# A change to a kernel

A Trainium2 kernel in raw Bass. Each change is traced through the code before it is run; then its result is given, and at the end why.

## The inputs

From the reference program:

~~~python
kernel_name = 'mk_seq_preln_d1_jaxref_r8_34f60e'
_drawn_inputs = setup_inputs
def setup_inputs(seed: int=0):
    np.random.seed(seed)
    _w = jnp.asarray
    def _L0_attn_setup():
        import jax, jax.numpy as jnp
        import numpy as np
        EPS = 1e-05
        NUM_HEADS = 16
        FEATURE_DIM = 16
        CHUNK = 64
        def _phi(x):
            f = x.shape[-1]
            return (x[..., :, None] * x[..., None, :]).reshape(*x.shape[:-1], f * f)
        key = jax.random.key(seed)
        ks = jax.random.split(key, 5)
        b, l, d = (4, 256, 128)
        h, f = (NUM_HEADS, FEATURE_DIM)
        hd = d // h
        scale = 0.02
        return {'hidden_states': jax.random.normal(ks[0], (b, l, d), jnp.float32), 'Wq': jax.random.normal(ks[1], (d, h * f), jnp.float32) * scale, 'Wk': jax.random.normal(ks[2], (d, h * f), jnp.float32) * scale, 'Wv': jax.random.normal(ks[3], (d, h * hd), jnp.float32) * scale, 'Wo': jax.random.normal(ks[4], (h * hd, d), jnp.float32) * scale}
    _L0_attn_in = _L0_attn_setup()
    def _L0_ffn_setup():
        import jax, jax.numpy as jnp
        import numpy as np
        B, S, D, E, K = (4, 256, 128, 8, 2)
        H = 4 * D
        key = jax.random.key(seed)
        ks = jax.random.split(key, 4)
        sc = lambda n: 1.0 / np.sqrt(n)
        return {'x': jax.random.normal(ks[0], (B, S, D), jnp.float32), 'gate_w': jax.random.normal(ks[1], (D, E), jnp.float32) * sc(D), 'gate_b': jnp.zeros((E,), jnp.float32), 'w1': jax.random.normal(ks[2], (E, D, H), jnp.float32) * sc(D), 'b1': jnp.zeros((E, H), jnp.float32), 'w2': jax.random.normal(ks[3], (E, H, D), jnp.float32) * sc(H), 'b2': jnp.zeros((E, D), jnp.float32)}
    _L0_ffn_in = _L0_ffn_setup()
    _d = {'L0_attn_hidden_states': _L0_attn_in['hidden_states'], 'L0_attn_Wq': _L0_attn_in['Wq'], 'L0_attn_Wk': _L0_attn_in['Wk'], 'L0_attn_Wv': _L0_attn_in['Wv'], 'L0_attn_Wo': _L0_attn_in['Wo'], 'L0_ffn_gate_w': _L0_ffn_in['gate_w'], 'L0_ffn_gate_b': _L0_ffn_in['gate_b'], 'L0_ffn_w1': _L0_ffn_in['w1'], 'L0_ffn_b1': _L0_ffn_in['b1'], 'L0_ffn_w2': _L0_ffn_in['w2'], 'L0_ffn_b2': _L0_ffn_in['b2']}
    _x0 = _d['L0_attn_hidden_states']
    _d['L0_attn_hidden_states'] = jax.random.normal(jax.random.fold_in(jax.random.key(seed), 1), (16, 256, 128), dtype=_x0.dtype)
    del _x0
    return _d
def setup_inputs(seed=0):
    import zlib
    import numpy as np
    out = dict(_drawn_inputs(seed))
    spreads = {'L0_ffn_gate_b': (0.0, 0.1), 'L0_ffn_b1': (0.0, 0.1), 'L0_ffn_b2': (0.0, 0.1)}
    factors = {}
    for name, (base, spread) in spreads.items():
        noise = np.random.default_rng([zlib.crc32(name.encode()), seed]).standard_normal(out[name].shape)
        drawn = base * np.exp(spread * noise) if base else spread * noise
        out[name] = jnp.asarray(drawn.astype(out[name].dtype))
    for name, factor in factors.items():
        out[name] = (out[name] * factor).astype(out[name].dtype)
    return out
~~~

## The kernel

This version passes the check below. Parts that the changes do not touch are left out, as marked.

~~~python
import numpy as np
import concourse.bass as bass
from concourse import mybir
from contextlib import ExitStack
class Turn:
    def __init__(self, n, lap, slot):
        self.n, self.lap, self.slot = n, lap, slot
def turn(offset, ring, total, lap=None):
    if lap is None:
        return Turn(offset, offset // ring, offset % ring) if 0 <= offset < total else None
    return Turn(lap * ring + offset, lap + offset // ring, offset % ring)
def after(engine, semaphore, count):
    if not (isinstance(count, int) and count <= 0):
        engine.wait_ge(semaphore, count)
def wait_apart(engine, semaphore, count, met):
    if not isinstance(count, int):
        count = engine.to_reg(count)
    engine.wait_ge(*met)
    engine.wait_ge(semaphore, count)
def attention_moe_kernel(nc, x, Wq, Wk, Wv, Wo, gate_w, gate_b, w1, b1, w2, b2, out):
    fp32 = mybir.dt.float32
    bf16 = mybir.dt.bfloat16
    i32 = mybir.dt.int32
    ALU = mybir.AluOpType
    ACT = mybir.ActivationFunctionType
    AX = mybir.AxisListType
    NB, L, D = x.shape
    P = 128
    NTK = L // P
    H, F, HD = 16, 16, 8
    E, _, FF = w1.shape
    FC = FF // P
    TOK = NB * L
    LN_EPS = 1e-5
    ATT_EPS = 1e-5
    TINY = 1e-30
    Q_SCALE = float(F) ** -0.5
    HG = P // F
    NG = H // HG
    PARTS = 3
    K_SLOTS = (0, 0, 0, 1, 1, 2)
    Q_SLOTS = (0, 1, 2, 0, 1, 0)
    SLOTS = len(K_SLOTS)
    KS = SLOTS * F
    GROUPS = 4
    GH = H // GROUPS
    STRIP = 32
    SUB = 16
    REGION = TOK + P
    ROWW = 2 * D + 4
    IDCOL = 2 * D
    NOWHERE = TOK
    TILES = TOK // P + E - 1
    RING = 4
    region = nc.dram_tensor("expert_rows", (E * REGION + P, ROWW), fp32, kind="Internal").ap()
    scratch = nc.dram_tensor("qk_parts", (2, 2, PARTS, H, F, L), bf16, kind="Internal").ap()
    ctx = ExitStack()
    with ctx:
        def sb(name, shape, dt=fp32):
            return ctx.enter_context(nc.sbuf_tensor(name, shape, dt))
        def sem(name):
            return ctx.enter_context(nc.semaphore(name))
# ... lines 63 to 68 left out
        w1_sb = sb("w1_sb", [P, E * FF])
        w2_sb = sb("w2_sb", [P, E * FC * D])
        b1_sb = sb("b1_sb", [P, E * FF])
        b2_sb = sb("b2_sb", [P, E * D])
        ident = sb("ident", [P, P])
        before = sb("before", [P, P], bf16)
# ... lines 75 to 93 left out
        parts = [[sb(f"parts{o}{i}", [P, PARTS, NG * L], bf16) for i in range(2)] for o in range(2)]
        rest = [sb(f"rest{o}", [P, NG * L]) for o in range(2)]
# ... lines 96 to 116 left out
        score = sb("score", [P, NTK, E])
# ... lines 118 to 144 left out
        xr = [sb(f"xr{i}", [P, ROWW]) for i in range(RING)]
        xwT = [sb(f"xwT{i}", [P, P]) for i in range(2)]
        hb = [sb(f"hb{i}", [P, FF]) for i in range(2)]
        hT = [sb(f"hT{i}", [P, FF]) for i in range(2)]
        x2b = [sb(f"x2b{i}", [P, D]) for i in range(2)]
        y_sb = [sb(f"y_sb{i}", [P, D]) for i in range(RING)]
        bank = [ctx.enter_context(nc.psum_tensor(f"bank{i}", [P, 512], fp32)) for i in range(8)]
        score_bank = bank[0:3]
        av_bank = bank[3:5]
# ... lines 154 to 158 left out
        attn_w = sem("attn_w")
        moe_w = sem("moe_w")
# ... lines 161 to 175 left out
        rest_ready = [sem("q_rest"), sem("k_rest")]
        mid_ready = [sem("q_mid"), sem("k_mid")]
        low_ready = [sem("q_low"), sem("k_low")]
        parts_out = [sem(f"parts_out{i}") for i in range(2)]
        stack_in = [sem(f"stack_in{i}") for i in range(2)]
        v_done = sem("v_done")
        v_ready = sem("v_ready")
# ... lines 183 to 189 left out
        o_ready = sem("o_ready")
# ... lines 191 to 200 left out
        x2nT_ready = sem("x2nT_ready")
# ... lines 202 to 216 left out
        xwt_done = sem("xwt_done")
# ... lines 218 to 223 left out
        x2b_ready = sem("x2b_ready")
        y_ready = sem("y_ready")
        y_out = [sem(f"y_out{i}") for i in range(RING)]
        ROUTE_STEPS = 15
        consts = (pool_const, 2)
        ATTN_WEIGHTS = 6 * 16
        MOE_WEIGHTS = 4 * 16
        PERIODS = NB + 4
        LOOP_FROM, LOOP_LAPS = 4, (NB - 6) // 2
        def periods(engine, period):
            def item_at(p, lap=None):
                return lambda lag, total=NB: turn(p - lag, 2, total, lap)
            for p in range(LOOP_FROM):
                period(item_at(p))
            with engine.Fori(0, LOOP_LAPS) as lap:
                for p in range(LOOP_FROM, LOOP_FROM + 2):
                    period(item_at(p, lap))
            for p in range(LOOP_FROM + 2 * LOOP_LAPS, PERIODS):
                period(item_at(p))
        def upto(count):
            return min(count, NB) if isinstance(count, int) else count
        def steps(engine, step):
            def item_at(s, lap=None):
                return lambda lag: turn(s - lag, RING, TILES, lap)
# ... lines 248 to 257 left out
        def _(sp):
# ... lines 259 to 266 left out
            def load_x(b):
                after(sp, xn_ready, b.n - 1)
                sp.dma_start(x_ln[b.slot][:, :, :], x_tiles(b)).then_inc(x_ln_in[b.slot], 16)
            def load_residual(b):
                after(sp, x2_ready, b.n - 1)
                sp.dma_start(x_res[b.slot][:, :, :], x_tiles(b)).then_inc(x_res_in[b.slot], 16)
            def x_tiles(b):
                return x[bass.ds(b.n, 1)].rearrange("a (j p) d -> p (a j) d", p=P)
# ... lines 275 to 281 left out
            for dst, src in ((wq_sb, Wq), (wk_sb, Wk), (wv_sb, Wv), (wo_sb, Wo), (gw_sb, gate_w)):
                if dst is wq_sb:
                    load_x(turn(0, 2, NB))
                sp.dma_start(dst[:, :], src).then_inc(attn_w, 16)
            sp.dma_start(gb_sb[:, :], gate_b.partition_broadcast(P)).then_inc(attn_w, 16)
            load_x(turn(1, 2, NB))
            def period(at):
                if (b := at(1)):
                    load_stacks(b)
                if (b := at(-2)):
                    load_x(b)
                if (b := at(2)):
                    load_residual(b)
                if (b := at(0)):
                    store_parts(b, 0)
                    store_parts(b, 1)
            periods(sp, period)
            sp.wait_ge(counts_ready, 1)
            sp.wait_ge(pool_const, 1)
            for e in range(E):
                n = sp.value_load(count_i[0:1, e:e + 1], min_val=0, max_val=TOK)
                sp.dma_start(region[bass.ds(n + e * REGION, P), :], pad_rows[:, :]).then_inc(pads_in, 16)
            for i in range(2):
                sp.wait_ge(rows_out[i], 16 * NTK * (NB // 2))
            sp.wait_ge(pads_in, 16 * (E + 1))
            sp.wait_ge(table_ready, 1)
            def load_tile(t):
                after(sp, y_out[t.slot], 16 * t.lap)
                at_row = sp.value_load(row_i[0:1, bass.ds(t.n, 1)], min_val=0, max_val=E * REGION)
                sp.dma_start(xr[t.slot][:, :], region[bass.ds(at_row, P), :]).then_inc(xr_in[t.slot], 16)
            with sp.Fori(0, TILES // RING) as lap:
                for s in range(RING):
                    load_tile(turn(s, RING, TILES, lap))
            for s in range(TILES // RING * RING, TILES):
                load_tile(turn(s, RING, TILES))
            for i in range(RING):
                sp.wait_ge(y_out[i], 16 * ((TILES - 1 - i) // RING + 1))
        @block.scalar
        def _(act):
            act.dma_start(w1_sb[:, :].rearrange("p (e n) -> p e n", e=E),
                          w1.rearrange("e d n -> d e n")).then_inc(moe_w, 16)
            act.dma_start(w2_sb[:, :].rearrange("p (e c n) -> p e c n", e=E, c=FC),
                          w2.rearrange("e (c f) n -> f e c n", c=FC)).then_inc(moe_w, 16)
            act.dma_start(b1_sb[:, :], b1.rearrange("e n -> (e n)").partition_broadcast(P)).then_inc(moe_w, 16)
            act.dma_start(b2_sb[:, :], b2.rearrange("e n -> (e n)").partition_broadcast(P)).then_inc(moe_w, 16)
            act.wait_ge(pool_const, 1)
            act.dma_start(region[E * REGION:E * REGION + P, :], pad_rows[:, :]).then_inc(pads_in, 16)
            def square(b, g):
                for k in range(3):
                    act.wait_ge(scored, 12 * b.n + 3 * g + k + 1)
                    if k == 0:
                        after(act, av_done, GROUPS * (b.n - 1) + g + 1)
                    nc.scalar.activation(scores[g][:, k, :, :].rearrange("p h t -> p (h t)"),
                                         score_bank[k][:, :], ACT.Square, scale=Q_SCALE).then_inc(squared, 1)
            def exponent(b):
                act.wait_ge(shifted_ready, b.n + 1)
                after(act, onehot_ready, b.n)
                nc.scalar.activation(expo[:, :, :], shifted[:, :, :], ACT.Exp).then_inc(expo_ready, 1)
            def copy_xnT(b):
                act.wait_ge(tn_done, b.n + 1)
                after(act, v_done, b.n - 1)
                nc.scalar.copy(xnT[b.slot][:, :], p6[:, 0:L]).then_inc(xnT_ready, 1)
            def high(b, o):
                act.wait_ge(proj_done[o], b.n + 1)
                after(act, parts_out[b.slot], 32 * b.lap)
                nc.scalar.copy(parts[o][b.slot][:, 0, :], (p6, p5)[o][:, :]).then_inc(high_ready[o], 1)
            def copy_u(b, g):
                act.wait_ge(av_done, GROUPS * b.n + 2 * g + 2)
                after(act, tu_done, b.n)
                nc.scalar.copy(u_sb[g][:, :], av_bank[g][:, 0:L]).then_inc(u_ready, 1)
            def copy_oT(b):
                act.wait_ge(to_done, b.n + 1)
                after(act, wo_done, b.n)
                nc.scalar.copy(oT[:, :], p7[:, 0:L]).then_inc(oT_ready, 1)
            def copy_x2nT(b):
                act.wait_ge(tx_done, b.n + 1)
                after(act, gate_done, b.n)
                nc.scalar.copy(x2nT[:, :], p6[:, 0:L]).then_inc(x2nT_ready, 1)
            def period(at):
                new, core, tail, route = at(0), at(2), at(3), at(4)
                if core:
                    square(core, 0)
                if route:
                    exponent(route)
                if new:
                    copy_xnT(new)
                if core:
                    square(core, 1)
                if tail:
                    copy_oT(tail)
                if new:
                    high(new, 0)
                if core:
                    square(core, 2)
                    copy_u(core, 0)
                if new:
                    high(new, 1)
                if core:
                    square(core, 3)
                if tail:
                    copy_x2nT(tail)
                if core:
                    copy_u(core, 1)
            periods(act, period)
            def step(at):
                if (t := at(1)):
                    act.wait_ge(ht_done, t.n + 1)
                    after(act, down_done, t.n - 1)
                    nc.scalar.activation(hT[t.slot % 2][:, :], hT_bank[t.slot % 2][:, :],
                                         ACT.Relu).then_inc(hT_ready, 1)
                if (t := at(-1)):
                    copy_xwT(t)
# ... lines 394 to 400 left out
        def _(pool):
# ... lines 402 to 423 left out
            def mask(b, g):
                for k, of in ((0, 1), (2, 3)):
                    wait_apart(pool, squared, 12 * b.n + 3 * g + of, consts)
                    nc.gpsimd.affine_select(out=scores[g][:, k, :, :], in_=scores[g][:, k, :, :],
                                            compare_op=ALU.is_ge, fill=0.0, base=0,
                                            pattern=[[0, GH], [1, P]], channel_multiplier=-1).then_inc(masked, 1)
            def reciprocal_root(b, mv, ve, rstd, stats, var, done):
                wait_apart(pool, stats, b.n + 1, consts)
                nc.gpsimd.tensor_scalar_add(ve[:, :], mv[:, :, 1], LN_EPS).then_inc(var, 1)
                pool.wait_ge(var, b.n + 1)
                nc.gpsimd.tensor_tensor(rstd[:, :], ve[:, :], minus_half[:, :], ALU.pow).then_inc(done, 1)
            def low(b, o):
                pool.wait_ge(mid_ready[o], b.n + 1)
                nc.gpsimd.tensor_tensor(parts[o][b.slot][:, 2, :], rest[o][:, :], parts[o][b.slot][:, 1, :],
                                        ALU.subtract).then_inc(low_ready[o], 1)
            def compare(b):
                pool.wait_ge(logit_ready, b.n + 1)
                after(pool, onehot_ready, b.n)
                for j in range(NTK):
                    last = nc.gpsimd.tensor_tensor(gap[:, j, :, :], logit[:, j, :].unsqueeze(1).broadcast_to([P, E, E]),
                                                   logit[:, j, :].unsqueeze(2).broadcast_to([P, E, E]), ALU.subtract)
                last.then_inc(gap_ready, 1)
            def scatter(b):
                wait_apart(pool, row_ready, b.n + 1, consts)
                for j in range(NTK):
                    nc.gpsimd.indirect_dma_start(
                        out=region, out_offset=bass.IndirectOffsetOnAxis(ap=slot_i[b.slot][:, j:j + 1], axis=0),
                        in_=row[b.slot][:, j, :], in_offset=None).then_inc(rows_out[b.slot], 16)
            def norm1(b):
                reciprocal_root(b, mv1, ve1, rstd1, ln1_stats, ln1_var, ln1_rstd)
            norm1(turn(0, 2, NB))
            def period(at):
                new, core, tail, route, ahead_ = at(0), at(2), at(3), at(4), at(-1)
                if core:
                    mask(core, 0)
                if route:
                    compare(route)
                if core:
                    mask(core, 1)
                if new:
                    low(new, 0)
                if core:
                    mask(core, 2)
                if tail:
                    reciprocal_root(tail, mv2, ve2, rstd2, ln2_stats, ln2_var, ln2_rstd)
                if new:
                    low(new, 1)
                if core:
                    mask(core, 3)
                if ahead_:
                    norm1(ahead_)
                if route:
                    scatter(route)
            periods(pool, period)
            pool.wait_ge(moe_w, MOE_WEIGHTS)
            pool.wait_ge(table_ready, 1)
            def add_bias(t):
                e = pool.value_load(expert_i[0:1, bass.ds(t.n, 1)], min_val=0, max_val=E - 1)
                pool.wait_ge(xr_in[t.slot], 16 * (t.lap + 1))
                after(pool, y_ready, t.n - 1)
                nc.gpsimd.tensor_tensor(x2b[t.slot % 2][:, :], xr[t.slot][:, D:2 * D],
                                        b2_sb[:, bass.ds(e * D, D)], ALU.add).then_inc(x2b_ready, 1)
            def scatter_out(t):
                wait_apart(pool, y_ready, t.n + 1, consts)
                nc.gpsimd.indirect_dma_start(
                    out=out.rearrange("b l d -> (b l) d"),
                    out_offset=bass.IndirectOffsetOnAxis(ap=xr[t.slot][:, IDCOL:IDCOL + 1].bitcast(i32), axis=0),
                    in_=y_sb[t.slot][:, :], in_offset=None,
                    bounds_check=TOK - 1, oob_is_err=False).then_inc(y_out[t.slot], 16)
            def step(at):
                if (t := at(0)):
                    add_bias(t)
                if (t := at(2)):
                    scatter_out(t)
            steps(pool, step)
        @block.vector
        def _(dve):
# ... lines 501 to 516 left out
            def norm1_stats(b):
                dve.wait_ge(x_ln_in[b.slot], 16 * (b.lap + 1))
                norm_stats(b, x_ln[b.slot], stats1, mv1, ln1_step, ln1_stats)
            def norm1_apply(b):
                dve.wait_ge(ln1_rstd, b.n + 1)
                after(dve, tn_done, b.n)
                for j in range(NTK):
                    ins = nc.vector.tensor_scalar(xn[:, j, :], x_ln[b.slot][:, j, :], mv1[:, j, 0:1],
                                                  rstd1[:, j:j + 1], ALU.subtract, ALU.mult)
                ins.then_inc(xn_ready, 1)
            def split(b, o):
                dve.wait_ge(high_ready[o], b.n + 1)
                after(dve, low_ready[o], b.n)
                nc.vector.tensor_tensor(rest[o][:, :], (p6, p5)[o][:, :], parts[o][b.slot][:, 0, :],
                                        ALU.subtract).then_inc(rest_ready[o], 1)
                dve.wait_ge(rest_ready[o], b.n + 1)
                nc.vector.tensor_copy(parts[o][b.slot][:, 1, :], rest[o][:, :]).then_inc(mid_ready[o], 1)
            def place_v(b):
                dve.wait_ge(v_done, b.n + 1)
                after(dve, av_done, GROUPS * (b.n - 1))
                for r in range(2):
                    ins = nc.vector.tensor_copy(
                        v_ext[b.slot][:, :, r, :, SUB * r:SUB * r + HD],
                        p5[:, 0:NTK * H * HD].rearrange("p (j x r d) -> p j x r d", j=NTK, r=2, d=HD)[:, :, :, r, :])
                ins.then_inc(v_ready, 1)
            def divide(b):
                dve.wait_ge(tu_done, b.n + 1)
                heads = p5[:, :].rearrange("p (j h w) -> p j h w", h=HG, w=SUB)
                nc.vector.tensor_scalar_add(den[:, :, :], heads[:, :, :, HD], ATT_EPS).then_inc(den_step, 1)
                dve.wait_ge(den_step, 2 * b.n + 1)
                nc.vector.reciprocal(rden[:, :, :], den[:, :, :]).then_inc(den_step, 1)
                dve.wait_ge(den_step, 2 * b.n + 2)
                after(dve, to_done, b.n)
                nc.vector.tensor_tensor(o_sb[:, :, :, :].rearrange("p j g (h d) -> p (j g) h d", d=HD),
                                        heads[:, :, :, 0:HD],
                                        rden[:, :, :].unsqueeze(3).broadcast_to([P, NG * NTK, HG, HD]),
                                        ALU.mult).then_inc(o_ready, 1)
# ... lines 554 to 562 left out
            def norm2_apply(b):
                dve.wait_ge(ln2_rstd, b.n + 1)
                after(dve, tx_done, b.n - 1)
                for j in range(NTK):
                    ins = nc.vector.tensor_scalar(x2n[b.slot][:, j, :], row[b.slot][:, j, D:2 * D],
                                                  mv2[:, j, 0:1], rstd2[:, j:j + 1], ALU.subtract, ALU.mult)
                ins.then_inc(x2n_ready, 1)
            def wide(ap):
                return ap.unsqueeze(2).broadcast_to([P, NTK, E])
            def shared(ap):
                return ap.unsqueeze(1).broadcast_to([P, NTK, E])
# ... lines 574 to 582 left out
            def route_choice(b):
                def stepped(k, ins):
                    ins.then_inc(route_step, 1)
                    dve.wait_ge(route_step, ROUTE_STEPS * b.n + k)
                dve.wait_ge(expo_ready, b.n + 1)
                stepped(2, nc.vector.reduce_sum(esum[:, :], expo[:, :, :], AX.X))
                stepped(3, nc.vector.reciprocal(rsum[:, :], esum[:, :]))
                stepped(4, nc.vector.tensor_tensor(score[:, :, :], expo[:, :, :], wide(rsum[:, :]), ALU.mult))
                stepped(5, nc.vector.scalar_tensor_tensor(out=key0[:, :, :], in0=score[:, :, :], scalar=0.0,
                                                          in1=shared(number1[:, :]), op0=ALU.is_gt, op1=ALU.mult))
                dve.wait_ge(gap_ready, b.n + 1)
                stepped(6, nc.vector.tensor_tensor(ahead[:, :, :, :], gap[:, :, :, :],
                                                   ties[:, :, :].unsqueeze(1).broadcast_to([P, NTK, E, E]),
                                                   ALU.is_ge))
                stepped(7, nc.vector.reduce_sum(rank[:, :, :], ahead[:, :, :, :], AX.X))
                stepped(8, nc.vector.scalar_tensor_tensor(out=key[:, :, :], in0=rank[:, :, :], scalar=1.5,
                                                          in1=key0[:, :, :], op0=ALU.is_lt, op1=ALU.mult))
                stepped(9, nc.vector.reduce_max(chosen[:, :], key[:, :, :], AX.X))
                after(dve, prefix_done, b.n)
                nc.vector.tensor_tensor(onehot[:, :, :], key[:, :, :], wide(chosen[:, :]),
                                        ALU.is_equal).then_inc(onehot_ready, 1)
                dve.wait_ge(onehot_ready, b.n + 1)
                stepped(10, nc.vector.tensor_tensor(picked[:, :, :], onehot[:, :, :], score[:, :, :], ALU.mult))
                stepped(11, nc.vector.reduce_sum(weight[:, :], picked[:, :, :], AX.X))
                for j in range(NTK):
                    nc.vector.tensor_scalar(row[b.slot][:, j, 0:D], x2n[b.slot][:, j, :], weight[:, j:j + 1], None,
                                            ALU.mult)
                nc.vector.tensor_copy(row[b.slot][:, :, IDCOL].bitcast(i32), token[:, :])
                stepped(12, nc.vector.tensor_scalar_add(token[:, :], token[:, :], float(L)))
            def route_place(b):
                dve.wait_ge(prefix_done, b.n + 1)
                nc.vector.tensor_tensor(place[:, :, :], p7[:, 0:NTK * E].rearrange("p (j e) -> p j e", j=NTK),
                                        shared(base[:, :]), ALU.add).then_inc(route_step, 1)
                dve.wait_ge(route_step, ROUTE_STEPS * b.n + 13)
                nc.vector.tensor_tensor(base[:, :], base[:, :], p7[:, NTK * E:(NTK + 1) * E],
                                        ALU.add).then_inc(prefix_read, 1)
                nc.vector.tensor_tensor(placed[:, :, :], onehot[:, :, :], place[:, :, :],
                                        ALU.mult).then_inc(route_step, 1)
                dve.wait_ge(route_step, ROUTE_STEPS * b.n + 14)
                nc.vector.reduce_sum(nth[:, :], placed[:, :, :], AX.X).then_inc(route_step, 1)
                dve.wait_ge(route_step, ROUTE_STEPS * b.n + 15)
                nc.vector.scalar_tensor_tensor(out=slot_i[b.slot][:, :], in0=chosen[:, :], scalar=float(REGION),
                                               in1=nth[:, :], op0=ALU.mult, op1=ALU.add).then_inc(row_ready, 1)
            norm1_stats(turn(0, 2, NB))
            norm1_apply(turn(0, 2, NB))
            dve.wait_ge(attn_w, ATTN_WEIGHTS)
            def period(at):
                new, vb, tail, route, ahead_ = at(0), at(1), at(3), at(4), at(-1)
                if route:
                    route_logits(route)
                if tail:
                    divide(tail)
                if route:
                    route_choice(route)
                if new:
                    split(new, 0)
                if tail:
                    residual(tail)
                if new:
                    split(new, 1)
                if tail:
                    norm2_apply(tail)
                if vb:
                    place_v(vb)
                if ahead_:
                    norm1_stats(ahead_)
                if route:
                    route_place(route)
                if ahead_:
                    norm1_apply(ahead_)
            periods(dve, period)
            ts = [0]
            def stepped(ins):
                ts[0] += 1
                ins.then_inc(table_step, 1)
                dve.wait_ge(table_step, ts[0])
# ... lines 659 to 685 left out
            def step(at):
                if (t := at(0)):
                    dve.wait_ge(up_done, t.n + 1)
                    after(dve, ht_done, t.n - 1)
                    e = dve.value_load(expert_i[0:1, bass.ds(t.n, 1)], min_val=0, max_val=E - 1)
                    nc.vector.tensor_tensor(hb[t.slot % 2][:, :], up_bank[t.slot % 2][:, :],
                                            b1_sb[:, bass.ds(e * FF, FF)], ALU.add).then_inc(hb_ready, 1)
                if (t := at(2)):
                    dve.wait_ge(down_done, t.n + 1)
                    dve.wait_ge(x2b_ready, t.n + 1)
                    after(dve, y_out[t.slot], 16 * t.lap)
                    nc.vector.tensor_tensor(y_sb[t.slot][:, :], down_bank[t.slot % 2][:, 0:D],
                                            x2b[t.slot % 2][:, :], ALU.add).then_inc(y_ready, 1)
            steps(dve, step)
        @block.tensor
        def _(pe):
            def mm(o, l, r, start=True, stop=True):
                return nc.tensor.matmul(o, lhsT=l, rhs=r, start=start, stop=stop)
            def transpose(o, i):
                return nc.tensor.transpose(o, i, ident[:, :])
            def score(b, g):
                if g == 0:
                    pe.wait_ge(stack_in[b.slot], 16 * 2 * SLOTS * (b.lap + 1))
                qs, ks = stack[0][b.slot], stack[1][b.slot]
                for k, (kt, qt) in enumerate(((0, 0), (0, 1), (1, 1))):
                    after(pe, squared, 12 * b.n + 3 * (g - 1) + k + 1)
                    for c in range(GH):
                        h = HG * (g // 2) + 2 * c + g % 2
                        last = mm(score_bank[k][:, c * P:(c + 1) * P], ks[:, h, kt * P:(kt + 1) * P],
                                  qs[:, h, qt * P:(qt + 1) * P])
                    last.then_inc(scored, 1)
            def weigh(b, g):
                gg, r = g // 2, g % 2
                pe.wait_ge(masked, 8 * b.n + 2 * g + 2)
                if g == 0:
                    pe.wait_ge(v_ready, b.n + 1)
                if r == 0:
                    after(pe, u_ready, 2 * (b.n - 1) + gg + 1)
                v = v_ext[b.slot]
                for c in range(GH):
                    mm(av_bank[gg][STRIP * c:STRIP * (c + 1), 0:L], v[:, 0, r, GH * gg + c, :],
                       scores[g][:, 0:2, c, :], start=r == 0, stop=False)
                for c in range(GH):
                    last = mm(av_bank[gg][STRIP * c:STRIP * (c + 1), P:L], v[:, 1, r, GH * gg + c, :],
                              scores[g][:, 2, c, :], start=False, stop=r == 1)
                last.then_inc(av_done, 1)
            def transpose_u(b, vb):
                pe.wait_ge(u_ready, 2 * b.n + 2)
                after(pe, v_ready, upto(b.n + 2))
                for g in range(NG):
                    for j in range(NTK):
                        c = j * NG + g
                        last = transpose(p5[:, c * P:(c + 1) * P], u_sb[g][:, j * P:(j + 1) * P])
                last.then_inc(tu_done, 1)
            def transpose_xn(b):
                pe.wait_ge(xn_ready, b.n + 1)
                after(pe, x2nT_ready, b.n - 3)
                for j in range(NTK):
                    last = transpose(p6[:, j * P:(j + 1) * P], xn[:, j, :])
                last.then_inc(tn_done, 1)
            def project(b, o):
                pe.wait_ge(xnT_ready, b.n + 1)
                if o == 1:
                    after(pe, o_ready, b.n - 2)
                for g in range(NG):
                    last = mm((p6, p5)[o][:, g * L:(g + 1) * L], (wq_sb, wk_sb)[o][:, g * P:(g + 1) * P],
                              xnT[b.slot][:, :])
                last.then_inc(proj_done[o], 1)
            def project_v(b):
                after(pe, rest_ready[1], upto(b.n + 2))
                for j in range(NTK):
                    last = mm(p5[:, j * P:(j + 1) * P], xnT[b.slot][:, j * P:(j + 1) * P], wv_sb[:, :])
                last.then_inc(v_done, 1)
            def transpose_o(b):
                pe.wait_ge(o_ready, b.n + 1)
                after(pe, logit_ready, b.n)
                for j in range(NTK):
                    last = transpose(p7[:, j * P:(j + 1) * P], o_sb[:, j, :, :].rearrange("p g n -> p (g n)"))
                last.then_inc(to_done, 1)
            def project_o(b):
                pe.wait_ge(oT_ready, b.n + 1)
                for j in range(NTK):
                    last = mm(p7[:, j * P:(j + 1) * P], oT[:, j * P:(j + 1) * P], wo_sb[:, :])
                last.then_inc(wo_done, 1)
            def transpose_x2n(b):
                pe.wait_ge(x2n_ready, b.n + 1)
                after(pe, rest_ready[0], upto(b.n + 4))
                for j in range(NTK):
                    last = transpose(p6[:, j * P:(j + 1) * P], x2n[b.slot][:, j, :])
                last.then_inc(tx_done, 1)
            def gate(b):
                pe.wait_ge(x2nT_ready, b.n + 1)
                after(pe, prefix_read, b.n)
                for j in range(NTK):
                    last = mm(p7[:, j * E:(j + 1) * E], x2nT[:, j * P:(j + 1) * P], gw_sb[:, :])
                last.then_inc(gate_done, 1)
            def prefix(b):
                pe.wait_ge(onehot_ready, b.n + 1)
                after(pe, x2_ready, upto(b.n + 2))
                mm(p7[:, 0:E], before[:, :], onehot[:, 0, :])
                mm(p7[:, E:2 * E], before[:, :], onehot[:, 1, :], stop=False)
                mm(p7[:, E:2 * E], ones[:, :], onehot[:, 0, :], start=False)
                mm(p7[:, 2 * E:3 * E], ones[:, :], onehot[:, 0, :], stop=False)
                mm(p7[:, 2 * E:3 * E], ones[:, :], onehot[:, 1, :], start=False).then_inc(prefix_done, 1)
            pe.wait_ge(pool_const, 2)
            pe.wait_ge(attn_w, ATTN_WEIGHTS)
            def period(at):
                new, vb, core, tail, route = at(0), at(1), at(2), at(3), at(4)
                if core:
                    score(core, 0)
                if tail:
                    transpose_u(tail, vb)
                if new:
                    transpose_xn(new)
                if core:
                    score(core, 1)
                    weigh(core, 0)
                if tail:
                    transpose_o(tail)
                if new:
                    project(new, 0)
                if core:
                    score(core, 2)
                    weigh(core, 1)
                if tail:
                    project_o(tail)
                if new:
                    project(new, 1)
                if core:
                    score(core, 3)
                    weigh(core, 2)
                if tail:
                    transpose_x2n(tail)
                if vb:
                    project_v(vb)
                if route:
                    prefix(route)
                if core:
                    weigh(core, 3)
                if tail:
                    gate(tail)
            periods(pe, period)
            pe.wait_ge(moe_w, MOE_WEIGHTS)
            pe.wait_ge(table_ready, 1)
            def transpose_xw(t):
                pe.wait_ge(xr_in[t.slot], 16 * (t.lap + 1))
                after(pe, xwT_ready, t.n)
                transpose(xw_bank[:, 0:P], xr[t.slot][:, 0:D]).then_inc(xwt_done, 1)
            def go_up(t):
                e = pe.value_load(expert_i[0:1, bass.ds(t.n, 1)], min_val=0, max_val=E - 1)
# ... lines 836 to 853 left out
            def step(at):
                if (t := at(0)):
                    go_up(t)
                if (t := at(1)):
                    transpose_h(t)
                if (t := at(2)):
                    go_down(t)
                if (t := at(-1)):
                    transpose_xw(t)
            transpose_xw(turn(0, RING, TILES))
            steps(pe, step)
_INS = ['L0_attn_hidden_states', 'L0_attn_Wq', 'L0_attn_Wk', 'L0_attn_Wv', 'L0_attn_Wo', 'L0_ffn_gate_w',
        'L0_ffn_gate_b', 'L0_ffn_w1', 'L0_ffn_b1', 'L0_ffn_w2', 'L0_ffn_b2']
def kernel(**inputs):
# ... lines 868 to 873 left out
    for name in _INS:
        a = _np.ascontiguousarray(inputs[name])
        arrays[f"in_{name}"] = a
        args.append(nc.dram_tensor(f"in_{name}", a.shape, _mybir.dt.from_np(a.dtype), kind="ExternalInput").ap())
    shape = inputs[_INS[0]].shape
    args.append(nc.dram_tensor("out_0", shape, _mybir.dt.float32, kind="ExternalOutput").ap())
# ... lines 880 to 883 left out
~~~

## The check

Each version is built for the chip and then run in the instruction-level simulator with its race detector on. The run must end, and the outputs must be finite and agree with the reference within bounds. A version can fail by a data race, a semaphore race, a deadlock, NaN or inf, wrong values, a read of memory that it has not written, or a refusal by the build. The simulator fills memory that was never written with NaN and refuses most reads of bytes that still belong to an earlier tile.

## Change 1, to the kernel above

~~~diff
--- before.py
+++ after.py
@@ -147,6 +147,7 @@
         hb = [sb(f"hb{i}", [P, FF]) for i in range(2)]
         hT = [sb(f"hT{i}", [P, FF]) for i in range(2)]
         x2b = [sb(f"x2b{i}", [P, D]) for i in range(2)]
+        token_of = [sb(f"token_of{i}", [P, 1], i32) for i in range(RING)]
         y_sb = [sb(f"y_sb{i}", [P, D]) for i in range(RING)]
         bank = [ctx.enter_context(nc.psum_tensor(f"bank{i}", [P, 512], fp32)) for i in range(8)]
         score_bank = bank[0:3]
@@ -228,12 +229,12 @@
         consts = (pool_const, 2)
         ATTN_WEIGHTS = 6 * 16
         MOE_WEIGHTS = 4 * 16
-        PERIODS = NB + 4
-        LOOP_FROM, LOOP_LAPS = 4, (NB - 6) // 2
+        PERIODS = NB + 5
+        LOOP_FROM, LOOP_LAPS = 5, (NB - 7) // 2
         def periods(engine, period):
             def item_at(p, lap=None):
                 return lambda lag, total=NB: turn(p - lag, 2, total, lap)
-            for p in range(LOOP_FROM):
+            for p in range(-1, LOOP_FROM):
                 period(item_at(p))
             with engine.Fori(0, LOOP_LAPS) as lap:
                 for p in range(LOOP_FROM, LOOP_FROM + 2):
@@ -284,13 +285,12 @@
                     load_x(turn(0, 2, NB))
                 sp.dma_start(dst[:, :], src).then_inc(attn_w, 16)
             sp.dma_start(gb_sb[:, :], gate_b.partition_broadcast(P)).then_inc(attn_w, 16)
-            load_x(turn(1, 2, NB))
             def period(at):
                 if (b := at(1)):
                     load_stacks(b)
                 if (b := at(-2)):
                     load_x(b)
-                if (b := at(2)):
+                if (b := at(3)):
                     load_residual(b)
                 if (b := at(0)):
                     store_parts(b, 0)
@@ -306,11 +306,14 @@
             sp.wait_ge(pads_in, 16 * (E + 1))
             sp.wait_ge(table_ready, 1)
             def load_tile(t):
-                after(sp, y_out[t.slot], 16 * t.lap)
+                after(sp, xwt_done, t.n - RING + 1)
+                after(sp, x2b_ready, t.n - RING + 1)
                 at_row = sp.value_load(row_i[0:1, bass.ds(t.n, 1)], min_val=0, max_val=E * REGION)
                 sp.dma_start(xr[t.slot][:, :], region[bass.ds(at_row, P), :]).then_inc(xr_in[t.slot], 16)
-            with sp.Fori(0, TILES // RING) as lap:
-                for s in range(RING):
+            for s in range(RING):
+                load_tile(turn(s, RING, TILES))
+            with sp.Fori(0, TILES // RING - 1) as lap:
+                for s in range(RING, 2 * RING):
                     load_tile(turn(s, RING, TILES, lap))
             for s in range(TILES // RING * RING, TILES):
                 load_tile(turn(s, RING, TILES))
@@ -318,14 +321,21 @@
                 sp.wait_ge(y_out[i], 16 * ((TILES - 1 - i) // RING + 1))
         @block.scalar
         def _(act):
-            act.dma_start(w1_sb[:, :].rearrange("p (e n) -> p e n", e=E),
-                          w1.rearrange("e d n -> d e n")).then_inc(moe_w, 16)
-            act.dma_start(w2_sb[:, :].rearrange("p (e c n) -> p e c n", e=E, c=FC),
-                          w2.rearrange("e (c f) n -> f e c n", c=FC)).then_inc(moe_w, 16)
-            act.dma_start(b1_sb[:, :], b1.rearrange("e n -> (e n)").partition_broadcast(P)).then_inc(moe_w, 16)
-            act.dma_start(b2_sb[:, :], b2.rearrange("e n -> (e n)").partition_broadcast(P)).then_inc(moe_w, 16)
             act.wait_ge(pool_const, 1)
             act.dma_start(region[E * REGION:E * REGION + P, :], pad_rows[:, :]).then_inc(pads_in, 16)
+            def load_experts(p):
+                if p == 1:
+                    act.dma_start(w1_sb[:, :].rearrange("p (e n) -> p e n", e=E),
+                                  w1.rearrange("e d n -> d e n")).then_inc(moe_w, 16)
+                if p == 2:
+                    act.dma_start(w2_sb[:, :].rearrange("p (e c n) -> p e c n", e=E, c=FC),
+                                  w2.rearrange("e (c f) n -> f e c n", c=FC)).then_inc(moe_w, 16)
+                if p == 3:
+                    act.dma_start(b1_sb[:, :], b1.rearrange("e n -> (e n)").partition_broadcast(P)
+                                  ).then_inc(moe_w, 16)
+                if p == 4:
+                    act.dma_start(b2_sb[:, :], b2.rearrange("e n -> (e n)").partition_broadcast(P)
+                                  ).then_inc(moe_w, 16)
             def square(b, g):
                 for k in range(3):
                     act.wait_ge(scored, 12 * b.n + 3 * g + k + 1)
@@ -345,6 +355,9 @@
                 act.wait_ge(proj_done[o], b.n + 1)
                 after(act, parts_out[b.slot], 32 * b.lap)
                 nc.scalar.copy(parts[o][b.slot][:, 0, :], (p6, p5)[o][:, :]).then_inc(high_ready[o], 1)
+            def middle(b, o):
+                act.wait_ge(rest_ready[o], b.n + 1)
+                nc.scalar.copy(parts[o][b.slot][:, 1, :], rest[o][:, :]).then_inc(mid_ready[o], 1)
             def copy_u(b, g):
                 act.wait_ge(av_done, GROUPS * b.n + 2 * g + 2)
                 after(act, tu_done, b.n)
@@ -358,30 +371,36 @@
                 after(act, gate_done, b.n)
                 nc.scalar.copy(x2nT[:, :], p6[:, 0:L]).then_inc(x2nT_ready, 1)
             def period(at):
-                new, core, tail, route = at(0), at(2), at(3), at(4)
+                new, core, late, tail, route, nxt = at(0), at(2), at(3), at(4), at(5), at(-1)
                 if core:
                     square(core, 0)
+                if new:
+                    high(new, 0)
                 if route:
                     exponent(route)
+                if core:
+                    square(core, 1)
                 if new:
-                    copy_xnT(new)
-                if core:
-                    square(core, 1)
-                if tail:
-                    copy_oT(tail)
+                    middle(new, 0)
+                    high(new, 1)
+                if late:
+                    copy_u(late, 1)
+                if core:
+                    square(core, 2)
                 if new:
-                    high(new, 0)
-                if core:
-                    square(core, 2)
-                    copy_u(core, 0)
-                if new:
-                    high(new, 1)
-                if core:
-                    square(core, 3)
+                    middle(new, 1)
                 if tail:
                     copy_x2nT(tail)
                 if core:
-                    copy_u(core, 1)
+                    square(core, 3)
+                if nxt:
+                    copy_xnT(nxt)
+                if late:
+                    copy_oT(late)
+                if core:
+                    copy_u(core, 0)
+                if new and isinstance(new.n, int):
+                    load_experts(new.n)
             periods(act, period)
             def step(at):
                 if (t := at(1)):
@@ -432,10 +451,6 @@
                 nc.gpsimd.tensor_scalar_add(ve[:, :], mv[:, :, 1], LN_EPS).then_inc(var, 1)
                 pool.wait_ge(var, b.n + 1)
                 nc.gpsimd.tensor_tensor(rstd[:, :], ve[:, :], minus_half[:, :], ALU.pow).then_inc(done, 1)
-            def low(b, o):
-                pool.wait_ge(mid_ready[o], b.n + 1)
-                nc.gpsimd.tensor_tensor(parts[o][b.slot][:, 2, :], rest[o][:, :], parts[o][b.slot][:, 1, :],
-                                        ALU.subtract).then_inc(low_ready[o], 1)
             def compare(b):
                 pool.wait_ge(logit_ready, b.n + 1)
                 after(pool, onehot_ready, b.n)
@@ -451,29 +466,23 @@
                         in_=row[b.slot][:, j, :], in_offset=None).then_inc(rows_out[b.slot], 16)
             def norm1(b):
                 reciprocal_root(b, mv1, ve1, rstd1, ln1_stats, ln1_var, ln1_rstd)
-            norm1(turn(0, 2, NB))
             def period(at):
-                new, core, tail, route, ahead_ = at(0), at(2), at(3), at(4), at(-1)
+                core, tail, route, nxt = at(2), at(4), at(5), at(-1)
                 if core:
                     mask(core, 0)
                 if route:
                     compare(route)
-                if core:
-                    mask(core, 1)
-                if new:
-                    low(new, 0)
-                if core:
-                    mask(core, 2)
                 if tail:
                     reciprocal_root(tail, mv2, ve2, rstd2, ln2_stats, ln2_var, ln2_rstd)
-                if new:
-                    low(new, 1)
-                if core:
-                    mask(core, 3)
-                if ahead_:
-                    norm1(ahead_)
+                if nxt:
+                    norm1(nxt)
+                if core:
+                    mask(core, 1)
+                    mask(core, 2)
                 if route:
                     scatter(route)
+                if core:
+                    mask(core, 3)
             periods(pool, period)
             pool.wait_ge(moe_w, MOE_WEIGHTS)
             pool.wait_ge(table_ready, 1)
@@ -482,12 +491,15 @@
                 pool.wait_ge(xr_in[t.slot], 16 * (t.lap + 1))
                 after(pool, y_ready, t.n - 1)
                 nc.gpsimd.tensor_tensor(x2b[t.slot % 2][:, :], xr[t.slot][:, D:2 * D],
-                                        b2_sb[:, bass.ds(e * D, D)], ALU.add).then_inc(x2b_ready, 1)
+                                        b2_sb[:, bass.ds(e * D, D)], ALU.add)
+                after(pool, y_out[t.slot], 16 * t.lap)
+                nc.gpsimd.tensor_copy(token_of[t.slot][:, :],
+                                      xr[t.slot][:, IDCOL:IDCOL + 1].bitcast(i32)).then_inc(x2b_ready, 1)
             def scatter_out(t):
                 wait_apart(pool, y_ready, t.n + 1, consts)
                 nc.gpsimd.indirect_dma_start(
                     out=out.rearrange("b l d -> (b l) d"),
-                    out_offset=bass.IndirectOffsetOnAxis(ap=xr[t.slot][:, IDCOL:IDCOL + 1].bitcast(i32), axis=0),
+                    out_offset=bass.IndirectOffsetOnAxis(ap=token_of[t.slot][:, 0:1], axis=0),
                     in_=y_sb[t.slot][:, :], in_offset=None,
                     bounds_check=TOK - 1, oob_is_err=False).then_inc(y_out[t.slot], 16)
             def step(at):
@@ -526,11 +538,12 @@
                 ins.then_inc(xn_ready, 1)
             def split(b, o):
                 dve.wait_ge(high_ready[o], b.n + 1)
-                after(dve, low_ready[o], b.n)
                 nc.vector.tensor_tensor(rest[o][:, :], (p6, p5)[o][:, :], parts[o][b.slot][:, 0, :],
                                         ALU.subtract).then_inc(rest_ready[o], 1)
-                dve.wait_ge(rest_ready[o], b.n + 1)
-                nc.vector.tensor_copy(parts[o][b.slot][:, 1, :], rest[o][:, :]).then_inc(mid_ready[o], 1)
+            def low(b, o):
+                dve.wait_ge(mid_ready[o], b.n + 1)
+                nc.vector.tensor_tensor(parts[o][b.slot][:, 2, :], rest[o][:, :], parts[o][b.slot][:, 1, :],
+                                        ALU.subtract).then_inc(low_ready[o], 1)
             def place_v(b):
                 dve.wait_ge(v_done, b.n + 1)
                 after(dve, av_done, GROUPS * (b.n - 1))
@@ -623,33 +636,34 @@
                 dve.wait_ge(route_step, ROUTE_STEPS * b.n + 15)
                 nc.vector.scalar_tensor_tensor(out=slot_i[b.slot][:, :], in0=chosen[:, :], scalar=float(REGION),
                                                in1=nth[:, :], op0=ALU.mult, op1=ALU.add).then_inc(row_ready, 1)
-            norm1_stats(turn(0, 2, NB))
-            norm1_apply(turn(0, 2, NB))
-            dve.wait_ge(attn_w, ATTN_WEIGHTS)
             def period(at):
-                new, vb, tail, route, ahead_ = at(0), at(1), at(3), at(4), at(-1)
+                new, vb, late, tail, route, nxt = at(0), at(1), at(3), at(4), at(5), at(-1)
                 if route:
                     route_logits(route)
-                if tail:
-                    divide(tail)
-                if route:
-                    route_choice(route)
                 if new:
                     split(new, 0)
                 if tail:
                     residual(tail)
+                if nxt:
+                    norm1_stats(nxt)
+                if route:
+                    route_choice(route)
+                if new:
+                    low(new, 0)
+                if tail:
+                    norm2_apply(tail)
                 if new:
                     split(new, 1)
-                if tail:
-                    norm2_apply(tail)
+                if nxt:
+                    norm1_apply(nxt)
+                if new:
+                    low(new, 1)
+                if late:
+                    divide(late)
+                if route:
+                    route_place(route)
                 if vb:
                     place_v(vb)
-                if ahead_:
-                    norm1_stats(ahead_)
-                if route:
-                    route_place(route)
-                if ahead_:
-                    norm1_apply(ahead_)
             periods(dve, period)
             ts = [0]
             def stepped(ins):
@@ -729,9 +743,9 @@
                     last = mm(av_bank[gg][STRIP * c:STRIP * (c + 1), P:L], v[:, 1, r, GH * gg + c, :],
                               scores[g][:, 2, c, :], start=False, stop=r == 1)
                 last.then_inc(av_done, 1)
-            def transpose_u(b, vb):
+            def transpose_u(b):
                 pe.wait_ge(u_ready, 2 * b.n + 2)
-                after(pe, v_ready, upto(b.n + 2))
+                after(pe, rest_ready[1], upto(b.n + 4))
                 for g in range(NG):
                     for j in range(NTK):
                         c = j * NG + g
@@ -739,20 +753,20 @@
                 last.then_inc(tu_done, 1)
             def transpose_xn(b):
                 pe.wait_ge(xn_ready, b.n + 1)
-                after(pe, x2nT_ready, b.n - 3)
+                after(pe, x2nT_ready, b.n - 4)
                 for j in range(NTK):
                     last = transpose(p6[:, j * P:(j + 1) * P], xn[:, j, :])
                 last.then_inc(tn_done, 1)
             def project(b, o):
                 pe.wait_ge(xnT_ready, b.n + 1)
                 if o == 1:
-                    after(pe, o_ready, b.n - 2)
+                    after(pe, v_ready, b.n - 1)
                 for g in range(NG):
                     last = mm((p6, p5)[o][:, g * L:(g + 1) * L], (wq_sb, wk_sb)[o][:, g * P:(g + 1) * P],
                               xnT[b.slot][:, :])
                 last.then_inc(proj_done[o], 1)
             def project_v(b):
-                after(pe, rest_ready[1], upto(b.n + 2))
+                after(pe, o_ready, b.n - 1)
                 for j in range(NTK):
                     last = mm(p5[:, j * P:(j + 1) * P], xnT[b.slot][:, j * P:(j + 1) * P], wv_sb[:, :])
                 last.then_inc(v_done, 1)
@@ -769,7 +783,7 @@
                 last.then_inc(wo_done, 1)
             def transpose_x2n(b):
                 pe.wait_ge(x2n_ready, b.n + 1)
-                after(pe, rest_ready[0], upto(b.n + 4))
+                after(pe, rest_ready[0], upto(b.n + 5))
                 for j in range(NTK):
                     last = transpose(p6[:, j * P:(j + 1) * P], x2n[b.slot][:, j, :])
                 last.then_inc(tx_done, 1)
@@ -790,40 +804,41 @@
             pe.wait_ge(pool_const, 2)
             pe.wait_ge(attn_w, ATTN_WEIGHTS)
             def period(at):
-                new, vb, core, tail, route = at(0), at(1), at(2), at(3), at(4)
+                new, vb, core, late, tail, route, nxt = at(0), at(1), at(2), at(3), at(4), at(5), at(-1)
                 if core:
                     score(core, 0)
-                if tail:
-                    transpose_u(tail, vb)
-                if new:
-                    transpose_xn(new)
-                if core:
-                    score(core, 1)
-                    weigh(core, 0)
-                if tail:
-                    transpose_o(tail)
-                if new:
-                    project(new, 0)
-                if core:
-                    score(core, 2)
-                    weigh(core, 1)
+                if late:
+                    weigh(late, 2)
                 if tail:
                     project_o(tail)
                 if new:
+                    project(new, 0)
+                if core:
+                    score(core, 1)
+                if late:
+                    weigh(late, 3)
+                if new:
                     project(new, 1)
                 if core:
-                    score(core, 3)
-                    weigh(core, 2)
+                    score(core, 2)
+                    weigh(core, 0)
+                if late:
+                    transpose_u(late)
                 if tail:
                     transpose_x2n(tail)
+                if route:
+                    prefix(route)
+                if core:
+                    score(core, 3)
+                    weigh(core, 1)
+                if tail:
+                    gate(tail)
                 if vb:
                     project_v(vb)
-                if route:
-                    prefix(route)
-                if core:
-                    weigh(core, 3)
-                if tail:
-                    gate(tail)
+                if nxt:
+                    transpose_xn(nxt)
+                if late:
+                    transpose_o(late)
             periods(pe, period)
             pe.wait_ge(moe_w, MOE_WEIGHTS)
             pe.wait_ge(table_ready, 1)
~~~

### Trace

1. The hunks, in order.
 - New SBUF tile `token_of` (RING × [P,1] i32).
 - `PERIODS` = NB+5, `LOOP_FROM` = 5, `LOOP_LAPS` = (NB-7)//2, prologue from p = -1.
 - SP: `load_x(1)` moves into the period, the residual lag becomes 3, and `load_tile` waits on `xwt_done` and `x2b_ready` with RING tiles peeled.
 - ACT: expert weight loads move into periods 1 to 4, a new `middle` writes `parts[..][:, 1, :]`, and the order changes.
 - Pool: `low` leaves, `norm1` moves, and `add_bias` gains a token copy. `scatter_out` takes its offsets from `token_of`.
 - DVE: `split` loses its copy and its `low_ready` wait, `low` arrives, and the `attn_w` wait goes.
 - PE: `transpose_u`, `transpose_xn`, `project(o=1)`, `project_v` and `transpose_x2n` get new waits. The period is reordered with `late` = p-3, `tail` = p-4, `route` = p-5, `nxt` = p+1.

2. Period ranges. NB = 16 gives PERIODS = 21 and LOOP_LAPS = 4. The static periods are -1..4, the loop covers 5..12, and the last static periods are 13..20. In the loop the largest index is lag -2 at p = 12, which is item 14; the smallest is lag 5 at p = 5, which is item 0. Item 15 of `route` is at p = 20. `load_x(1)` comes from p = -1 with count 0, so it issues at once. The indices hold.

3. Expert loads. `load_experts(new.n)` sees static n = 0..4, then 13..15. The values 1, 2, 3 and 4 each occur once, so `moe_w` reaches 64 and the readers wait for 64. Nothing else prints a use of those tiles before that.

4. Tile ring. TILES = 32+7 = 39. Peeled tiles 0..3, the loop of 8 laps gives 4..35, and the rest are 36..38. Could tile 4 overwrite `xr[0]` too early? It waits `xwt_done` >= 1 and `x2b_ready` >= 1. The first covers the PE read of columns 0:D. The second sits on the token copy, after the add on the same Pool queue. The Trainium skill's GPSIMD page says each core starts N+1 after finishing its share of N, and an instruction completes when all eight cores are done, so the copy's completion covers the add. Both instructions are core-local in partitions.

5. Who writes `token_of` before the scatter reads it? Pool writes it, DVE waits `x2b_ready` before `y_ready`, and Pool waits `y_ready` before the DMA. Reuse for tile t waits `y_out[slot]` >= 16*lap, which is the scatter of t-4, issued at step t-2. No cycle there. Token values up to 4096 survive an int copy exactly.

6. Splitting. `rest[o]` of item b is rewritten by `split(b+1, o)`. Its readers are `middle(b, o)` on ACT and `low(b, o)` on DVE. `low` waits `mid_ready`, so DVE has seen `middle` finish. `low` itself comes earlier on the same DVE queue. The next `split` waits `high_ready` for b+1. That covers the lost `low_ready` wait.

7. Bank p6 at the start. `transpose_xn(1)` runs in p = 0 after `project(0,0)`. It waits `xn_ready` >= 2, which is `norm1_apply(1)`, and DVE issues that after `split(0,0)` and `split(0,1)`. So the p6 data of item 0 are consumed. The same wait also orders `project(1,1)` of p = 1 behind `split(0,1)`: `after(pe, v_ready, b.n - 1)` has count 0 and does nothing, but the earlier `xn_ready` wait on PE suffices.

8. Bank p5 in the steady state. PE order in a period is `project(new,1)`, `transpose_u(late)`, `project_v(vb)`. For p = 8: `project(8,1)` waits `v_ready` >= 7, the `place_v(6)` of p = 7. `transpose_u(5)` waits `rest_ready[1]` >= 9, which is `split(8,1)`. `project_v(7)` waits `o_ready` >= 6, which is `divide(5)`. Every handover is guarded.

9. Bank p5 at the end. At p = 16 there is no `new`. `transpose_u(13)` must follow `place_v(14)`. PE has already run `weigh(14,0)`, which waits `v_ready` >= 15. At p = 17 `weigh(15,0)` waits for 16. At p = 18 `transpose_u(15)` follows `transpose_o(14)`, which waited `o_ready` >= 15. The drain is covered.

10. Bank p5 at the start. In p = 1, `new` = 1 and `vb` = 0; `core`, `late`, `tail` and `route` are None. PE then runs `project(1,0)`, `project(1,1)`, `project_v(0)`, `transpose_xn(2)`. `transpose_u`, the holder of `after(pe, rest_ready[1], upto(b.n + 4))`, does not run. What makes `project_v(0)` wait for the readers of item 1's K projection? Its only wait is `after(pe, o_ready, b.n - 1)`, count -1, which `after` drops. The removed line was `after(pe, rest_ready[1], upto(b.n + 2))`, which would have asked for 2.

11. Is there another order for that pair? The readers are `high(1,1)` on ACT, which copies `p5[:, :]` after `proj_done[1]` >= 2, and `split(1,1)` on DVE, which reads `p5[:, :]` after `high_ready[1]` >= 2. Both can start only after `project(1,1)` completes. PE waits before `project_v(0)` in p = 1 are `xnT_ready` >= 2, met by `copy_xnT(1)` of p = 0, and `v_ready` with count 0. Neither depends on ACT or DVE work of p = 1 on p5. The `transpose_xn(2)` wait on `xn_ready` >= 3, which would follow `split(1,1)`, comes after `project_v(0)` on PE. So PE writes `p5[:, 0:256]` while ACT and DVE read the same columns, with no edge.

12. p = 2 repeats it: `project_v(1)` has count 0 and `late` is None. PE waits on `squared` and `masked` can follow `high(2,1)` on ACT, but none follows DVE's `split(2,1)`. From p = 3 on `transpose_u(0)` supplies the wait.

13. Does a stop come earlier? In p = -1 and 0 the chain is `norm1_stats`, `norm1`, `norm1_apply`, `transpose_xn`, `copy_xnT`, `project`, `high`, `split`, `middle`, `low`; each waits on an earlier link, and no cycle shows. The DVE `attn_w` wait is gone, but its `route_logits` is left out and PE holds the weights wait upstream of the logits.

14. Weighing. The missing edge exists on every schedule, in period 1. The PSUM page says TensorE writing against ScalarE or VectorE reading one bank and quadrant is a collision. Corrupted K parts would also spoil values, but the unordered access is met first. The forecast is a data race on p5 between `project_v(0)` and `high(1,1)` / `split(1,1)`.

Verdict before the run: it fails with a data race (chance of passing: 4 in 100).

### Result

The version failed with a data race.

~~~text
PsumBankConflict: PSUM bank conflict (core 0): Activation READ(bank5) and the earlier PE WRITE(bank5) both use PSUM bank 5, partitions 0-31, and nothing orders them: the earlier instruction is PE instruction #14 and engine Activation is only synchronized with PE instructions through #12.
Prior Instruction I-3668 :  PE Matmult out=[dt.float32@bank5_set+128:[[512, 128], [1, 128]]] in=[dt.float32@wv_sb_set:[[128, 128], [1, 128]], dt.float32@xnT0_set+128:[[256, 128], [1, 128]]] start_tensor_calc=True stop_tensor_calc=True tile_size=(128, 128) tile_position=(0, 0)  update:S[v_done]++1
Current Instruction I-717 : ACT TensorCopy wait:S[k_done]>=2 out=[dt.bfloat16@parts11_set:[[1536, 128], [1, 512]]] in=[dt.float32@bank5_set:[[512, 128], [1, 512]]]  update:S[k_high]++1
~~~

## Trying a fix

Steps 10 and 11 found this fault. PE #14 is `project_v(0)` with j=1, reading `xnT0_set+128` and incrementing `v_done`. ACT is `high(1,1)`, writing `parts11` after `k_done` >= 2 (likely `proj_done[1]`). Step 12's period 2 needs the same order, so `project_v` must itself wait for `split(b+1,1)`, beside its kept `o_ready` wait.

~~~diff
--- before.py
+++ after.py
@@ -767,4 +767,5 @@
                 last.then_inc(proj_done[o], 1)
             def project_v(b):
+                after(pe, rest_ready[1], upto(b.n + 2))
                 after(pe, o_ready, b.n - 1)
                 for j in range(NTK):
~~~

`rest_ready[1]` >= b+2 follows `split(b+1,1)`, which itself follows `high(b+1,1)`, so both readers of bank 5 are done. `split` needs no PE work from `project_v` or later in its period; from period 3 `transpose_u` already asks for that count, and `upto` caps it at 16. Later increments follow on DVE, so no semaphore race appears. The remaining risk is a fault this stop hid, in left-out lines or the tile phase. Chance of passing: 82 in 100.

The patched version passed the check.

The pass confirms in the simulator that the added wait orders `project_v` behind bank 5's readers; the patched version was not run on a chip. The patch cures the fault. It restores one removed line, keeps the new `o_ready` wait and the reordered period, and gives up no permissible overlap. The try's "likely `proj_done[1]`" guesses at a left-out name. No other change hunk was tested alone.

## Why change 1 failed

A quadrant of a PSUM bank may be written again only once an ordering edge shows that its last readers on other engines are done; a wait whose count is not positive gives none. Before the change, `after(pe, rest_ready[1], upto(b.n + 2))` in `project_v` supplied that edge from the first item on.

The deciding rule is the checker's, and the Trainium skill's PSUM page agrees: TensorE writing beside a ScalarE or VectorE access of one bank and quadrant is a collision with wrong data. A chip could be harmed: the two accesses collide where they overlap in time, and the PE write can replace K columns that are not yet read.

The trace in hindsight. Step 12 errs in a detail: of the PE waits before `project_v(1)` in period 2, the `squared` waits of `score(0, 3)` follow `high(2, 1)`, but the `masked` waits do not, since they rest on `square(0, 0)` and `square(0, 1)`, which ACT runs before it.

Steps 10 and 11 decided the case and hold. Step 12's second gap, `project_v(1)` against `split(2, 1)` in period 2, was not reached by the failing run; the patched version closes it, because the restored wait asks for `rest_ready[1]` >= 3.

Step 13 rested partly on left-out lines such as `route_logits`; the passing run bears its no-cycle reading out in the simulator. The peeled tile loads of step 4 stand unaltered in the patched version, so the simulator accepts them; this shows nothing about the chip.

To carry over. When a reordering moves a PSUM handover wait onto another item's call, check the first periods, where that call does not yet run and its replacement's count is zero or negative, to see whether any wait still separates the bank's readers from the next writer.
